# A change to a kernel

A Trainium2 kernel in raw Bass. Each change is traced through the code before it is run; then its result is given, and at the end why.

## The inputs

The reference program's inputs, by name, type and shape:

~~~text
x: float32 [2, 1024, 256]
ctx_768: float32 [2, 77, 192]
L0_attn_Wq: float32 [256, 256]
L0_attn_Wk: float32 [256, 256]
L0_attn_Wv: float32 [256, 256]
L0_attn_Wo: float32 [256, 256]
L0_attn_last_k_init: float32 [63, 16, 16]
L0_attn_last_v_init: float32 [63, 16, 16]
L0_xattn_w_q: float32 [256, 1024]
L0_xattn_w_k: float32 [192, 1024]
L0_xattn_w_v: float32 [192, 1024]
L0_xattn_w_out: float32 [1024, 256]
L0_xattn_b_out: float32 [256]
L0_ffn_shared_w1: float32 [256, 1024]
L0_ffn_shared_b1: float32 [1024]
L0_ffn_shared_w2: float32 [1024, 256]
L0_ffn_shared_b2: float32 [256]
L0_ffn_router_w: float32 [256, 8]
L0_ffn_router_b: float32 [8]
L0_ffn_exp_w1: float32 [8, 256, 1024]
L0_ffn_exp_b1: float32 [8, 1024]
L0_ffn_exp_w2: float32 [8, 1024, 256]
L0_ffn_exp_b2: float32 [8, 256]
~~~

## The kernel

This version passes the check below. Parts that the changes do not touch are left out, as marked.

~~~python
import numpy as np
import concourse.bass as bass
from concourse import mybir
from concourse.alu_op_type import AluOpType as ALU
ACT = mybir.ActivationFunctionType
AX = mybir.AxisListType
F32 = mybir.dt.float32
F32R = mybir.dt.float32r
BF16 = mybir.dt.bfloat16
I32 = mybir.dt.int32
U32 = mybir.dt.uint32
P = 128
# ... lines 13 to 15 left out
class Region:
    def __init__(self, nc, start, end):
        self.nc, self.at, self.end = nc, start, end
    def place(self, name, shape, dtype):
        size = int(np.prod(shape[1:])) * (2 if dtype == BF16 else 4)
        t = self.nc.alloc_sbuf_tensor_at(name, shape, dtype, offset=self.at)
        self.at += (size + 63) // 64 * 64
        assert self.at <= self.end, (name, self.at, self.end)
        return t
def sweep(eng, base, pairs, body, stages=3, beside=()):
    lag = stages // 2 * 2
    for k in range(lag):
        body(base + k, k % 2, [n <= k for n in range(stages)])
        if k < len(beside):
            beside[k]()
    with eng.Fori(lag // 2, pairs) as j:
        body(base + j * 2, 0, [True] * stages)
        body(base + j * 2 + 1, 1, [True] * stages)
    for k in range(stages - 1):
        body(base + pairs * 2 + k, k % 2, [n > k for n in range(stages)])
def decoder_layer(nc, x, ctx, wq, wk, wv, wo, last_k, last_v, xq, xk, xv, xo, xb,
                  sw1, sb1, sw2, sb2, rw, rb, ew1, eb1, ew2, eb2, out):
    B, L, D = x.shape
    TOK = B * L
    NT = TOK // P
    TB = L // P
    W1, H, DH = last_k.shape
    W = W1 + 1
    DC = D // P
    CK, CD = ctx.shape[1:]
    XA = xq.shape[1]
    XH = 16
    XD = XA // XH
    HP = XA // P
# ... lines 50 to 52 left out
    E, _, FF = ew1.shape
    KF = FF // P
    BLOCKS = (2 * TOK) // P + 2 * E
# ... lines 56 to 63 stand in the diff
    top = nc.sbuf_usable_end
    keep = Region(nc, base, base + 24 * 1024)
    X = keep.place("X", [P, NT, D], F32)
# ... lines 67 to 74 stand in the diff
    zeros = keep.place("zeros", [P, D], F32)
    shared_b1 = keep.place("shared_b1", [P, KF], F32)
    rb_all = keep.place("rb_all", [P, E], F32)
    r1 = keep.at
# ... lines 79 to 82 left out
    PLACES = 3
    WN = 2 * KF * D
# ... lines 85 to 91 stand in the diff
    b1_all = reg.place("b1_all", [P, 2, FF], F32)
    b2_all = reg.place("b2_all", [P, 2, D], F32)
    reg = Region(nc, r2, r3)
# ... lines 95 to 98 left out
    reg = Region(nc, r3, top)
# ... lines 100 to 108 left out
    xn = reg.place("xn", [P, D], F32)
# ... lines 110 to 116 left out
    V = [reg.place(f"V{i}", [P, H, HROW], F32) for i in range(2)]
# ... lines 118 to 126 left out
    reg = Region(nc, r1, r2)
# ... lines 128 to 134 left out
    reg = Region(nc, r3b, top)
    VZ = P + 2 * CK + P
    VB = reg.place("VB", [P, HP, B, VZ], F32)
    reg = Region(nc, r2, r3)
    xv_sb = reg.place("xv_sb", [P, 2, XA], F32)
    w4 = reg.place("w4", [P, 4, DC, D], F32)
    xq_sb = reg.place("xq_sb", [P, DC, XA], F32)
# ... lines 142 to 149 stand in the diff
    xt2l = reg.place("xt2l", [P, DC, P], F32R)
    negm2 = reg.place("negm2", [P, XH], F32)
    den2 = reg.place("den2", [P, 2, XH], F32)
    prob2 = [reg.place(f"prob2_{i}", [P, XH, CK], F32) for i in range(2)]
    pth = reg.place("pth", [P, FC, P], F32R)
    ptl = reg.place("ptl", [P, FC, P], F32R)
    x3t = reg.place("x3t", [P, DC, P], F32)
# ... lines 157 to 163 stand in the diff
    htl = reg.place("htl", [P, KF, GN], F32R)
    xf_sb = reg.place("xf_sb", [P, D], F32)
    fxh = reg.place("fxh", [P, DC, P], F32R)
# ... lines 167 to 193 stand in the diff
        return sems[name]
# ... lines 195 to 199 left out
    passed = sem("passed")
    def pass_waits(eng):
        eng.sem_inc(passed, 1)
    ld = {n: sem("ld_" + n) for n in ("x", "w4", "ctx", "last", "lastv", "xq", "xk", "xv", "xo",
# ... lines 204 to 208 left out
    p_pe, p_act, p_dve = sem("p_pe"), sem("p_act"), sem("p_dve")
    wo_padded = sem("wo_padded")
    ks_hi, ks_lo, ks_dup = sem("ks_hi"), sem("ks_lo"), sem("ks_dup")
    a_names = ("ln", "xn", "xT", "xh", "xl", "qkv", "hi", "lo", "v", "qT", "qE", "qO", "kT",
               "kA", "kD", "pA", "pD", "S", "max", "exp", "tr", "ev0", "ev1", "pv", "rc", "rd", "rT", "rS", "on", "oh",
               "ol", "op", "x1")
    a = {n: sem("a_" + n) for n in a_names}
# ... lines 216 to 225 stand in the diff
    f_x, f_st = sem("f_x"), sem("f_st")
    h_names = ("xT", "xh", "xl", "up", "act", "hh", "hl", "dn", "y")
    h = {n: sem("h_" + n) for n in h_names}
    ld_b, ld_b_pool = sem("ld_b"), sem("ld_b_pool")
    g_y = [sem(f"g_y{t}") for t in range(NT)]
    g_add, g_done = sem("g_add"), sem("g_done")
    credited = [*a.values(), *c.values(), *f.values(), *a_vp, f_st]
    C = CREDIT
    block_ctx = nc.Block()
    block = block_ctx.__enter__()
    CH_WT, CH_WO, CH_CT, CH_KI, CH_WQ, CH_K, CH_V, CH_A, CH_VW = 0, 2, 3, 4, 5, 7, 9, 11, 19
    CHUNKS = 25
    HALF = FL // 2
# ... lines 239 to 242 left out
    def _(sp):
# ... lines 244 to 261 left out
        def prev_values(t, k):
            sp.wait_ge(a["pv"], C + 8 * t - 8)
            pass_waits(sp)
            if k == 0:
                sp.wait_ge(made, 3)
                sp.wait_ge(v_made, 6)
                src = vinit[W:P, :, :]
            else:
                sp.wait_ge(a["v"], C + t)
                src = V[1 - k % 2][W:P, :, :]
            for n in range(2):
                half = vprev[k % 2][n * W:(n + 1) * W, n:H:2, :]
                sp.dma_start(half, src[:, n:H:2, :]).then_inc(a_vp[k % 2], 16)
        with sp.Fori(0, B) as b:
            prev_values(b * TB, 0)
            prev_values(b * TB + 1, 1)
            with sp.Fori(1, TB // 2) as j:
                prev_values(b * TB + j * 2, 2)
# ... lines 280 to 308 stand in the diff
        sp.wait_ge(f["xT"], C + 2)
# ... lines 310 to 320 stand in the diff
        for s in credited:
            pool.sem_inc(s, C)
        steps = 0
        def did(ins):
            nonlocal steps
            steps += 1
            ins.then_inc(made_steps, 1)
# ... lines 328 to 368 left out
        def inverse_deviation(st, s, t):
            pool.wait_ge(s, C + t * 4 + 3)
# ... lines 371 to 386 stand in the diff
            if on[3]:
                pool.wait_ge(c["rd"], C + i - 2)
                pr = prob2[1 - par][:, :, :]
# ... lines 390 to 403 stand in the diff
                pool.tensor_tensor(xt, xt, shared_b2[:, :], ALU.add).then_inc(c["b2"], 1)
            if on[0]:
# ... lines 406 to 453 stand in the diff
    BANKS = ((PQ[0][:, 0, :], 0, 6), (PQ[0][:, 1, :], 6, 12), (PQ[1][:, 0, :], 12, XH))
    cross_x = PQ[1][:, 1, 0:D]
    cross_t = (PQ[2][:, 0, :], PQ[2][:, 1, :], PQ[3][:, 0, :])
    TCH = ((0, 4), (4, 8), (8, FC))
    cross_o = PQ[3][:, 1, 0:D]
    cross_l = PQ[3][:, 1, 512 - E:512]
    cross_x3 = PQ[1][:, 1, D:2 * D]
    up = PQ[0]
# ... lines 462 to 491 left out
    def _(pe):
# ... lines 493 to 507 left out
        ps = begins(CH_WO)
# ... lines 509 to 514 left out
        ps = begins(CH_CT)
# ... lines 516 to 521 left out
        ps = begins(CH_KI)
# ... lines 523 to 536 left out
        for first, w_sb, s in ((CH_K, xk_sb, "xk"), (CH_V, xv_sb, "xv")):
# ... lines 538 to 559 left out
        for n, (b, c0) in enumerate(VW_CH):
            ps = begins(CH_VW + n)
            for ch in range(c0, min(c0 + 4, FC)):
                M = vw_rows(ch)
# ... lines 564 to 574 left out
        def self_attention(i, par, on, starts=0):
# ... lines 576 to 672 left out
        def cross(i, par, on):
# ... lines 674 to 684 left out
            if on[1]:
                pe.wait_ge(c["xn"], C + i)
                pe.wait_ge(c["xl"], C + i - 1)
                pe.wait_ge(c["x3"], C + i - 5)
# ... lines 689 to 691 left out
            if on[4]:
# ... lines 693 to 698 stand in the diff
                        M = vw_rows(n)
# ... lines 700 to 702 left out
            if on[5]:
                pe.wait_ge(c["xn3"], C + i - 4)
# ... lines 705 to 710 left out
            if on[3]:
                pe.wait_ge(c["nrm"], C + i - 2)
                flat = prob2[1 - par][:, :, :].rearrange("p h k -> p (h k)")
                for k, (c0, c1) in enumerate(TCH):
                    pe.wait_ge(c["pl"], C + (i - 4) * 3 + k + 1)
                    for n in range(c0, c1):
                        M = vw_rows(n)
                        last = pe.transpose(cross_t[k][0:M, (n - c0) * P:(n - c0 + 1) * P], flat[:, n * P:n * P + M], ident[:, :])
                    last.then_inc(c["pT"], 1)
            if on[5]:
# ... lines 721 to 729 stand in the diff
            pe.wait_ge(c["x3c"], C + NT)
# ... lines 731 to 772 left out
        def routed_down(e, i):
# ... lines 774 to 776 left out
            for k in range(KF):
                at = DC * FF + k * D
                last = split_product(pe, down_y, (hth[:, k, 0:P], htl[:, k, 0:P]),
                                     [wts[:, place, part, at:at + D] for part in range(2)], k == 0, k == KF - 1)
            last.then_inc(f["dn"], 1)
        def routed_turns(i):
            for n in range(2):
                pe.wait_ge(f["act"], C + i * 2 + n + 1)
# ... lines 785 to 817 stand in the diff
                routed_transposes(i + 1)
                routed_down(e, i - 1)
                routed_turns(i)
            begin = end
        routed_down(E - 1, begin - 1)
# ... lines 823 to 829 left out
    def _(act):
# ... lines 831 to 852 left out
        for first in (CH_K, CH_V):
            for ch in range(2):
                act.wait_ge(p_pe, first + ch + 1)
                for q in range(2):
                    for r in range(2):
                        half = slice(r * XD, (r + 1) * XD)
                        src = PQ[(first + ch) % 4][half, 0, q * B * CK:(q + 1) * B * CK].rearrange("p (b k) -> p b k", b=B)
# ... lines 860 to 865 left out
        for n in range(8):
            b, ch, half = n // 4, n // 2 % 2, n % 2
            act.wait_ge(p_pe, CH_A + n + 1)
            copy(Ah[:, b, ch, half * HALF:(half + 1) * HALF].rearrange("p (a n) -> p a n", a=2),
                 PQ[(CH_A + n) % 4][:, :, 0:HALF // 2]).then_inc(p_act, 1)
# ... lines 871 to 882 stand in the diff
        def self_attention(i, par, on, starts=0):
            keys = self_qkv[:, 0, :].rearrange("p (c n) -> p c n", c=4)
            for u in range(8):
                w = u - 2
                n, is_on, _ = unit(i, par, on, w)
# ... lines 888 to 931 left out
        def cross(i, par, on):
            if on[6]:
                act.wait_ge(c["xn3"], C + i - 5)
                copy(XN3[:, bass.ds(i - 6, 1), :].rearrange("p t d -> p (t d)"), XN3c[:, :]).then_inc(c["x3c"], 1)
            if on[2]:
                act.wait_ge(c["rd"], C + i - 2)
                act.wait_ge(c["pT"], C + (i - 3) * 3)
            for k, (ps, h0, h1) in enumerate(BANKS):
                if on[2]:
                    act.wait_ge(c["max"], C + (i - 2) * 3 + k + 1)
                    for h in range(h0, h1):
                        last = nc.scalar.activation(prob2[par][:, h, :], ps[:, (h - h0) * CK:(h - h0 + 1) * CK], ACT.Exp,
                                                    bias=negm2[:, h:h + 1], accum_out=den2[:, 0, h:h + 1])
                    last.then_inc(c["exp"], 1)
                if on[1] and k == 0:
                    act.wait_ge(c["xT"], C + i)
                    act.wait_ge(c["S"], C + (i - 1) * 3)
                    copy(xt2h[:, :, :], cross_x.rearrange("p (c n) -> p c n", c=DC)).then_inc(c["xh"], 1)
            if on[5]:
                act.wait_ge(c["x3T"], C + i - 4)
                copy(x3t[:, :, :], cross_x3.rearrange("p (c n) -> p c n", c=DC)).then_inc(c["x3"], 1)
            if on[3]:
                act.wait_ge(c["o"], C + i - 3)
                for k, (c0, c1) in enumerate(TCH):
                    act.wait_ge(c["pT"], C + (i - 3) * 3 + k + 1)
                    if k < 2:
                        last = copy(pth[:, c0:c1, :], cross_t[k].rearrange("p (a n) -> p a n", a=4))
                    else:
                        copy(pth[:, c0, :], cross_t[k][:, 0:P])
                        last = copy(pth[0:FLAST, c0 + 1, :], cross_t[k][0:FLAST, P:2 * P])
                    last.then_inc(c["ph"], 1)
# ... lines 963 to 971 left out
        def group_gelu(g):
            for pair, bank in enumerate(pair_banks):
                act.wait_ge(h["up"], 4 * g + pair + 1)
                for k in range(2):
                    half = bank[:, k * GN:(k + 1) * GN]
                    kf = 2 * pair + k
                    nc.scalar.activation(half, half, ACT.Gelu, bias=shared_b1[:, kf:kf + 1]).then_inc(h["act"], 1)
                if pair:
                    group_high(g, pair - 1)
# ... lines 981 to 990 stand in the diff
            act.wait_ge(f["add"], C + i * 2 + n + 1)
            act.wait_ge(f["hT"], C + i * 2)
            nc.scalar.activation(hact[:, n * 512:(n + 1) * 512], up[:, n, :], ACT.Gelu).then_inc(f["act"], 1)
# ... lines 994 to 1004 left out
        total = act.value_load(ends[0:1, E - 1:E], min_val=2 * E, max_val=BLOCKS)
# ... lines 1006 to 1017 left out
    def _(dve):
# ... lines 1019 to 1041 left out
        for first in (CH_K, CH_V):
            for ch in range(2):
                dve.wait_ge(p_pe, first + ch + 1)
                for q in range(2):
                    for r in range(2):
                        half = slice(r * XD, (r + 1) * XD)
                        src = PQ[(first + ch) % 4][half, 1, q * B * CK:(q + 1) * B * CK].rearrange("p (b k) -> p b k", b=B)
# ... lines 1049 to 1054 left out
        for n in range(8):
            b, ch, half = n // 4, n // 2 % 2, n % 2
            cols = slice(half * HALF, (half + 1) * HALF)
            dve.wait_ge(p_act, CH_A + n + 1)
# ... lines 1059 to 1066 stand in the diff
            else:
                less_high(VWl[:, b, c0, :], ps[:, 0, 0:D], VWh[:, b, c0, :])
                last = less_high(VWl[0:FLAST, b, c0 + 1, :], ps[0:FLAST, 0, D:2 * D], VWh[0:FLAST, b, c0 + 1, :])
            last.then_inc(p_dve, 1)
        def layer_norm_steps(o, tile, st, s, free):
            def moments(t):
                pass_waits(dve)
# ... lines 1074 to 1098 left out
        def self_attention(i, par, on, starts=0):
            keys = self_qkv[:, 1, :].rearrange("p (c n) -> p c n", c=4)
            for u in range(8):
# ... lines 1102 to 1116 left out
                    dve.tensor_tensor(o_sb[:, :, :], self_o, o_sb[:, :, :], ALU.mult).then_inc(a["on"], 1)
# ... lines 1118 to 1149 left out
                if on[2] and u == 6:
                    dve.wait_ge(a["op"], C + i - 1)
                    xt = tile_of(i - 2)
                    dve.tensor_tensor(xt, self_m[:, 0:D], xt, ALU.add).then_inc(a["x1"], 1)
                if on[0] and u == 7:
                    dve.wait_ge(a["kT"], C + i + 1)
                    dve.tensor_copy(kst[par][:, 4:8, W:KW], keys).then_inc(a["kD"], 1)
        dve.tensor_copy(before_of(kst[0]), twice(kinit[:, :, :])).then_inc(a_k0, 1)
# ... lines 1158 to 1163 stand in the diff
                    return
                dve.wait_ge(c["ph"], C + (i - 4) * 3 + k + 1)
                c0, c1 = TCH[k]
                if k < 2:
                    last = less_high(ptl[:, c0:c1, :], cross_t[k].rearrange("p (a n) -> p a n", a=4), pth[:, c0:c1, :])
# ... lines 1169 to 1172 left out
            def peak(k):
                if not on[2]:
                    return
                ps, h0, h1 = BANKS[k]
                dve.wait_ge(c["exp"], C + (i - 3) * 3 + k + 1)
# ... lines 1178 to 1193 stand in the diff
            if on[5]:
                dve.wait_ge(c["x3c"], C + i - 5)
                normalized3(i - 5).then_inc(c["xn3"], 1)
            if on[0]:
                moments(i)
                variance(i)
# ... lines 1200 to 1206 stand in the diff
                moments3(t)
                variance3(t)
            if on[2]:
                dve.wait_ge(c["exp"], C + (i - 1) * 3)
                dve.wait_ge(c["nrm"], C + i - 2)
                dve.reciprocal(den2[:, 1, :], den2[:, 0, :]).then_inc(c["rd"], 1)
            if on[0]:
# ... lines 1214 to 1295 stand in the diff
        def group_low(g, pair):
# ... lines 1297 to 1299 left out
        def group_rows(g):
            for m, bank in enumerate(tile_banks):
                t = GT * g + m
                dve.wait_ge(h["dn"], t + 1)
                dve.wait_ge(c["b2"], C + t + 1)
                dve.tensor_tensor(X[:, t, :], bank, X[:, t, :], ALU.add).then_inc(h["y"], 1)
# ... lines 1306 to 1322 stand in the diff
        def routed_rows(e, i):
            dve.wait_ge(f["dn"], C + i + 1)
            dve.wait_ge(f_st, i * 16 + C)
            dve.tensor_tensor(y_sb[:, :], down_y, b2_all[:, e % 2, :], ALU.add).then_inc(f["y"], 1)
        def routed(e, i, rows):
            for n in range(2):
                dve.wait_ge(f["up"], C + i * 2 + n + 1)
                dve.tensor_tensor(up[:, n, :], up[:, n, :], b1_all[:, e % 2, n * 512:(n + 1) * 512], ALU.add).then_inc(f["add"], 1)
# ... lines 1331 to 1395 left out
~~~

## The check

Each version is built for the chip and then run in the instruction-level simulator with its race detector on. The run must end, and the outputs must be finite and agree with the reference within bounds. A version can fail by a data race, a semaphore race, a deadlock, NaN or inf, wrong values, a read of memory that it has not written, or a refusal by the build. The simulator fills memory that was never written with NaN and refuses most reads of bytes that still belong to an earlier tile.

## Change 1, to the kernel above

~~~diff
--- before.py
+++ after.py
@@ -56,8 +56,9 @@
     HROW = 32
     HG = H * HROW // P
     KW = P + W
-    slot_x = nc.dram_tensor("slot_x", [(BLOCKS + 2) * P, D], F32, kind="Internal").ap()
-    slot_y = nc.dram_tensor("slot_y", [BLOCKS * P, D], F32, kind="Internal").ap()
+    CAP = TOK // P
+    SLOTS = E * CAP + 2
+    slots = nc.dram_tensor("slots", [SLOTS * P, D], F32, kind="Internal").ap()
     xf = x.rearrange("b l d -> (b l) d").rearrange("(t p) d -> p t d", p=P)
     of = out.rearrange("b l d -> (b l) d").rearrange("(t p) d -> p t d", p=P)
     base = (nc.sbuf_base + 63) // 64 * 64
@@ -67,8 +68,8 @@
     ident = keep.place("ident", [P, P], F32)
     identb = keep.place("identb", [P, P], BF16)
     window = keep.place("window", [P, 2 * KW], BF16)
-    ones = keep.place("ones", [P, P], F32)
-    before = keep.place("before", [P, P], F32)
+    ones = keep.place("ones", [P, P], BF16)
+    before = keep.place("before", [P, P], BF16)
     rw_sb = keep.place("rw_sb", [P, DC, E], F32)
     minus_half = keep.place("minus_half", [P, 1], F32)
     b_out = keep.place("b_out", [P, D], F32)
@@ -85,7 +86,7 @@
     GT = 2
     GN = GT * P
     GROUPS = NT // GT
-    FRONT = 5
+    FRONT = 4
     reg = Region(nc, r1, r3)
     raw = reg.place("raw", [P, WN], F32)
     wts = reg.place("wts", [P, PLACES, 2, WN], F32R)
@@ -142,8 +143,27 @@
     wo_pad = reg.place("wo_pad", [P, DC, H, HROW], F32)
     reg = Region(nc, r3, top)
     XN3 = reg.place("XN3", [P, NT, D], F32)
+    logits = reg.place("logits", [P, NT, E], F32)
+    best = reg.place("best", [P, NT, 8], F32)
+    dest = reg.place("dest", [P, NT, 2], I32)
+    gate = reg.place("gate", [P, NT, 2], F32)
+    besti = reg.place("besti", [P, 8], U32)
+    bestf = reg.place("bestf", [P, 2], F32)
+    hot = reg.place("hot", [P, 2, E], F32)
+    prod = reg.place("prod", [P, 2, E], F32)
+    slot8 = reg.place("slot8", [P, E], F32)
+    base8 = reg.place("base8", [P, E], F32)
+    iota8 = reg.place("iota8", [P, E], F32)
+    sel = reg.place("sel", [P, E], BF16)
+    cum = [reg.place(f"cum{i}", [P, E], BF16) for i in range(2)]
+    counts = [reg.place(f"counts{i}", [1, E], F32) for i in range(5)]
+    countsi = [reg.place(f"countsi{i}", [1, E], I32) for i in range(2)]
+    ends = reg.place("ends", [1, E], I32)
+    iotab = reg.place("iotab", [1, BLOCKS + 2], F32)
+    later = reg.place("later", [1, BLOCKS + 2, E], F32)
+    tablef = reg.place("tablef", [1, BLOCKS + 2], F32)
+    table = reg.place("table", [1, BLOCKS + 2], I32)
     r3c = reg.at
-    logits = reg.place("logits", [P, NT, E], F32)
     XN3c = reg.place("XN3c", [P, D], F32)
     xn2 = reg.place("xn2", [P, D], F32)
     xt2h = reg.place("xt2h", [P, DC, P], F32R)
@@ -157,7 +177,7 @@
     stats2 = reg.place("stats2", [P, 16], F32)
     stats3 = reg.place("stats3", [P, 16], F32)
     shared_b2 = reg.place("shared_b2", [P, D], F32)
-    reg = Region(nc, r3c + NT * E * 4, top)
+    reg = Region(nc, r3c, top)
     gxh = reg.place("gxh", [P, DC, GN], F32R)
     gxl = reg.place("gxl", [P, DC, GN], F32R)
     hth = reg.place("hth", [P, KF, GN], F32R)
@@ -167,27 +187,16 @@
     fxl = reg.place("fxl", [P, DC, P], F32R)
     hact = reg.place("hact", [P, FF], F32)
     y_sb = reg.place("y_sb", [P, D], F32)
-    e8 = [reg.place(f"e8_{i}", [P, NT, E], F32) for i in range(6)]
-    s16 = [reg.place(f"s16_{i}", [P, NT], F32) for i in range(4)]
-    run = [reg.place(f"run{i}", [P, NT, E], F32) for i in range(3)]
-    best = reg.place("best", [P, NT, 8], F32)
-    besti = reg.place("besti", [P, NT, 8], U32)
-    bestf = reg.place("bestf", [P, NT, 2], F32)
-    gate = reg.place("gate", [P, NT, 2], F32)
-    destf = reg.place("destf", [P, 2, NT], F32)
-    dest = reg.place("dest", [P, 2, NT], I32)
-    iota8 = reg.place("iota8", [P, E], F32)
-    counts = [reg.place(f"counts{i}", [P, E], F32) for i in range(4)]
-    countsi = [reg.place(f"countsi{i}", [P, E], I32) for i in range(2)]
-    ends = reg.place("ends", [1, E], I32)
+    e8 = [reg.place(f"e8_{i}", [P, NT, E], F32) for i in range(2)]
+    p2 = [reg.place(f"p2_{i}", [P, NT, 2], F32) for i in range(2)]
+    s16 = [reg.place(f"s16_{i}", [P, NT], F32) for i in range(3)]
     reg = Region(nc, r1 + 4 * WN + 8 * WN, r3)
     ya = reg.place("ya", [P, NT, D], F32)
     yb = reg.place("yb", [P, NT, D], F32)
     PQ = [nc.alloc_psum_tensor(f"PQ{i}", [P, 2, 512], F32) for i in range(4)]
-    RT_SHIFTED, RT_SEL = 2, 10
-    sel = e8[4][:, :, :]
-    rank_ps, total_ps = PQ[3][:, 1, 0:NT * E], PQ[3][:, 1, NT * E:2 * NT * E]
-    run0 = run[2][:, :, :]
+    GT_SHIFTED = 2
+    RT_COUNTED = 7 * NT - 2
+    rank_ps, total_ps = PQ[3][:, 1, 512 - 2 * E:512 - E], PQ[3][:, 1, 512 - 3 * E:512 - 2 * E]
     sems = {}
     def sem(name):
         sems[name] = nc.alloc_semaphore(name)
@@ -216,10 +225,13 @@
     a_vp = [sem("a_vp0"), sem("a_vp1")]
     a_k0 = sem("a_k0")
     c_names = ("ln", "xn", "xT", "xh", "xl", "S", "max", "exp", "rd", "nrm", "pT", "ph", "pl", "o",
-               "x2", "bo", "ln3", "xn3", "x3c", "x3T", "x3", "lg", "lgc", "wh", "wl", "b2")
+               "x2", "ln3", "xn3", "x3c", "x3T", "x3", "lg", "lgc", "wh", "wl", "b2",
+               "sel", "rk", "dst")
     c = {n: sem("c_" + n) for n in c_names}
     rt, rt_act, rt_pe, rt_idx, rt_done = (sem(n) for n in ("rt", "rt_act", "rt_pe", "rt_idx", "rt_done"))
-    ld_raw, ld_raw_pool, w_split = sem("ld_raw"), sem("ld_raw_pool"), sem("w_split")
+    gt, vw_biased = sem("gt"), sem("vw_biased")
+    ld_raw, ld_raw_w1, ld_raw_w2 = sem("ld_raw"), sem("ld_raw_w1"), sem("ld_raw_w2")
+    w_high, w1_split, w2_split = sem("w_high"), sem("w1_split"), sem("w2_split")
     zeroed, scattered, z_made = sem("zeroed"), sem("scattered"), sem("z_made")
     f_names = ("xT", "xh", "xl", "up", "add", "act", "hT", "hh", "hl", "dn", "y")
     f = {n: sem("f_" + n) for n in f_names}
@@ -280,29 +292,22 @@
                 prev_values(b * TB + j * 2 + 1, 3)
         sp.wait_ge(a["x1"], C + NT)
         sp.dma_start(shared_b2[:, :], sb2.rearrange("(o n) -> o n", o=1).broadcast_to([P, D])).then_inc(ld["biases"], 16)
-        sp.wait_ge(z_made, 1)
-        slot_tiles = slot_x.rearrange("(t p) d -> t p d", p=P)
-        with sp.Fori(0, BLOCKS + 2) as t:
-            sp.dma_start(slot_tiles[bass.ds(t, 1)].rearrange("t p d -> p (t d)"), zeros[:, :]).then_inc(zeroed, 16)
-        slot_out = slot_y.rearrange("(t p) d -> t p d", p=P)
-        with sp.Fori(2 * NT, BLOCKS) as t:
-            sp.dma_start(slot_out[bass.ds(t, 1)].rearrange("t p d -> p (t d)"), zeros[:, :]).then_inc(zeroed, 16)
-        def raw_weights(e):
-            sp.wait_ge(w_split, 2 * (e + 1))
-            sp.dma_start(raw[:, 0:DC * FF].rearrange("p (c f) -> p c f", c=DC),
-                         ew1[e].rearrange("(c p) f -> p c f", p=P)).then_inc(ld_raw, 16)
-            sp.dma_start(raw[:, DC * FF:].rearrange("p (c n) -> p c n", c=KF),
-                         ew2[e].rearrange("(c p) n -> p c n", p=P)).then_inc(ld_raw, 16)
-        raw_weights(0)
+        slot_tiles = slots.rearrange("(t p) d -> t p d", p=P)
+        sp.wait_ge(c["o"], C + NT)
         for e in range(2):
             sp.dma_start(b1_all[:, e, :], eb1[e].rearrange("(o n) -> o n", o=1).broadcast_to([P, FF])).then_inc(ld_b, 16)
             sp.dma_start(b2_all[:, e, :], eb2[e].rearrange("(o n) -> o n", o=1).broadcast_to([P, D])).then_inc(ld_b, 16)
-        raw_weights(1)
         sp.wait_ge(scattered, 16 * 2 * NT)
         sp.wait_ge(rt_done, 1)
         total = sp.value_load(ends[0:1, E - 1:E], min_val=2 * E, max_val=BLOCKS)
+        def place_of(i):
+            return sp.value_load(table[0:1, bass.ds(i, 1)], min_val=0, max_val=SLOTS - 1)
         def load_block(i):
-            sp.dma_start(xf_sb[:, :], slot_tiles[bass.ds(i, 1)].rearrange("t p d -> p (t d)")).then_inc(f_x, 16)
+            at = place_of(i)
+            sp.dma_start(xf_sb[:, :], slot_tiles[bass.ds(at, 1)].rearrange("t p d -> p (t d)")).then_inc(f_x, 16)
+        def store_block(i):
+            at = place_of(i)
+            sp.dma_start(slot_tiles[bass.ds(at, 1)].rearrange("t p d -> p (t d)"), y_sb[:, :]).then_inc(f_st, 16)
         load_block(0)
         sp.wait_ge(f["xT"], C + 1)
         load_block(1)
@@ -310,11 +315,11 @@
         load_block(2)
         with sp.Fori(1, total) as i:
             sp.wait_ge(f["xT"], C + i + 2)
-            sp.dma_start(xf_sb[:, :], slot_tiles[bass.ds(i + 2, 1)].rearrange("t p d -> p (t d)")).then_inc(f_x, 16)
+            load_block(i + 2)
             sp.wait_ge(f["y"], C + i)
-            sp.dma_start(slot_out[bass.ds(i - 1, 1)].rearrange("t p d -> p (t d)"), y_sb[:, :]).then_inc(f_st, 16)
+            store_block(i - 1)
         sp.wait_ge(f["y"], C + total)
-        sp.dma_start(slot_out[bass.ds(total - 1, 1)].rearrange("t p d -> p (t d)"), y_sb[:, :]).then_inc(f_st, 16)
+        store_block(total - 1)
         sp.wait_ge(g_done, 16 * NT)
     @block.gpsimd
     def _(pool):
@@ -371,16 +376,26 @@
             pool.tensor_tensor(st[:, 8:9], st[:, 7:8], minus_half[:, :], ALU.pow).then_inc(s, 1)
         with pool.Fori(0, NT) as t:
             inverse_deviation(stats, a["ln"], t)
-        def split_weights(g):
-            if g < 3:
-                pool.wait_ge(ld_raw, 32 * (g + 1))
+        pool.wait_ge(a["x1"], C + NT)
+        pool.iota(iota8[:, :], pattern=[[1, E]], base=0, channel_multiplier=0,
+                  allow_small_or_imprecise_dtypes=True).then_inc(rt_idx, 1)
+        pool.iota(base8[:, :], pattern=[[TOK, E]], base=0, channel_multiplier=0,
+                  allow_small_or_imprecise_dtypes=True).then_inc(rt_idx, 1)
+        pool.iota(iotab[:, :], pattern=[[1, BLOCKS + 2]], base=0, channel_multiplier=0,
+                  allow_small_or_imprecise_dtypes=True).then_inc(rt_idx, 1)
+        def split_half(place, half, highs, done):
+            cols = slice(0, DC * FF) if half == 0 else slice(DC * FF, WN)
+            high, low = wts[:, place, 0, cols], wts[:, place, 1, cols]
+            pool.tensor_copy(high, raw[:, cols]).then_inc(w_high, 1)
+            pool.wait_ge(w_high, highs)
+            pool.tensor_tensor(low, raw[:, cols], high.bitcast(F32), ALU.subtract).then_inc(done, 1)
+        def load_half(e, half):
+            if half == 0:
+                pool.dma_start(raw[:, 0:DC * FF].rearrange("p (c f) -> p c f", c=DC),
+                               ew1[e].rearrange("(c p) f -> p c f", p=P)).then_inc(ld_raw_w1, 16)
             else:
-                pool.wait_ge(ld_raw_pool, 32 * (g - 2))
-            place = 0 if g == 0 else 1 + (g - 1) % 2
-            high, low = wts[:, place, 0, :], wts[:, place, 1, :]
-            pool.tensor_copy(high, raw[:, :]).then_inc(w_split, 1)
-            pool.wait_ge(w_split, 2 * g + 1)
-            pool.tensor_tensor(low, raw[:, :], high.bitcast(F32), ALU.subtract).then_inc(w_split, 1)
+                pool.dma_start(raw[:, DC * FF:].rearrange("p (c n) -> p c n", c=KF),
+                               ew2[e].rearrange("(c p) n -> p c n", p=P)).then_inc(ld_raw_w2, 16)
         pool.wait_ge(a["x1"], C + NT)
         pool.wait_ge(ld_raw, 32)
         def cross(i, par, on):
@@ -390,14 +405,15 @@
                 pool.tensor_tensor(pr, pr, den2[:, 1, :].unsqueeze(2).broadcast_to([P, XH, CK]), ALU.mult).then_inc(c["nrm"], 1)
             if on[1]:
                 t = i - 1
-                pool.wait_ge(c["xn"], C + t + 1)
-                xt = X[:, bass.ds(t, 1), :].rearrange("p t d -> p (t d)")
-                pool.tensor_tensor(xt, xt, b_out[:, :], ALU.add).then_inc(c["bo"], 1)
                 part = bass.ds(t * (WN // NT), WN // NT)
                 high, low = wts[:, 0, 0, part], wts[:, 0, 1, part]
                 pool.tensor_copy(high, raw[:, part]).then_inc(c["wh"], 1)
                 pool.wait_ge(c["wh"], C + t + 1)
                 pool.tensor_tensor(low, raw[:, part], high.bitcast(F32), ALU.subtract).then_inc(c["wl"], 1)
+                if t == NT - 1:
+                    pool.wait_ge(c["wl"], C + NT)
+                    load_half(0, 0)
+                    load_half(0, 1)
             if on[5]:
                 pool.wait_ge(c["xn3"], C + i - 4)
                 xt = X[:, bass.ds(i - 5, 1), :].rearrange("p t d -> p (t d)")
@@ -406,48 +422,49 @@
                 inverse_deviation(stats2, c["ln"], i)
             if on[4]:
                 inverse_deviation(stats3, c["ln3"], i - 4)
+            if on[7]:
+                t = i - 7
+                pool.wait_ge(c["dst"], C + t + 1)
+                pool.wait_ge(c["x3c"], C + t + 1)
+                for k in range(2):
+                    pool.indirect_dma_start(slots, bass.IndirectOffsetOnAxis(dest[:, t, k:k + 1], 0),
+                                            XN3[:, t, :], None).then_inc(scattered, 16)
         pool.wait_ge(ld["biases"], 32)
-        sweep(pool, 0, NT // 2, cross, 7)
-        pool.wait_ge(c["wl"], C + NT)
-        pool.sem_inc(w_split, 2)
-        pool.wait_ge(c["x2"], C + NT)
-        pool.iota(iota8[:, :], pattern=[[1, E]], base=0, channel_multiplier=0,
-                  allow_small_or_imprecise_dtypes=True).then_inc(rt_idx, 1)
-        pool.wait_ge(zeroed, 16 * (BLOCKS + 2 + BLOCKS - 2 * NT))
-        pool.wait_ge(c["x3c"], C + NT)
-        pool.wait_ge(rt_done, 1)
-        split_weights(1)
-        for t in range(NT):
-            for k in range(2):
-                pool.indirect_dma_start(slot_x, bass.IndirectOffsetOnAxis(dest[:, k, t:t + 1], 0),
-                                        XN3[:, t, :], None).then_inc(scattered, 16)
-        split_weights(2)
-        def load_weights(e):
-            pool.wait_ge(w_split, 2 * (e + 1))
-            pool.dma_start(raw[:, 0:DC * FF].rearrange("p (c f) -> p c f", c=DC),
-                           ew1[e].rearrange("(c p) f -> p c f", p=P)).then_inc(ld_raw_pool, 16)
-            pool.dma_start(raw[:, DC * FF:].rearrange("p (c n) -> p c n", c=KF),
-                           ew2[e].rearrange("(c p) n -> p c n", p=P)).then_inc(ld_raw_pool, 16)
-        load_weights(2)
-        for e in range(1, E):
-            done = pool.value_load(ends[0:1, e - 1:e], min_val=2, max_val=BLOCKS)
-            pool.wait_ge(f["y"], done + C)
-            pass_waits(pool)
+        pool.wait_ge(zeroed, 16 * 10)
+        pool.wait_ge(rt_idx, 3)
+        for i in range(NT + 7):
+            cross(i, i % 2, [0 <= i - n < NT for n in range(8)])
+        pool.wait_ge(c["o"], C + NT)
+        for e in range(E):
+            place = 1 + e % 2
+            if e == 2:
+                pool.wait_ge(rt_done, 1)
+            if e >= 2:
+                gone = pool.value_load(ends[0:1, e - 2:e - 1], min_val=2, max_val=BLOCKS)
+                pool.wait_ge(f["up"], gone * 2 + C)
+                pass_waits(pool)
+            pool.wait_ge(ld_raw_w1, 16 * (e + 1))
+            split_half(place, 0, 2 * e + 1, w1_split)
             if e + 1 < E:
-                pool.dma_start(b1_all[:, (e + 1) % 2, :],
-                               eb1[e + 1].rearrange("(o n) -> o n", o=1).broadcast_to([P, FF])).then_inc(ld_b_pool, 16)
-                pool.dma_start(b2_all[:, (e + 1) % 2, :],
-                               eb2[e + 1].rearrange("(o n) -> o n", o=1).broadcast_to([P, D])).then_inc(ld_b_pool, 16)
-                split_weights(e + 2)
-            if e + 2 < E:
-                load_weights(e + 2)
+                pool.wait_ge(w1_split, e + 1)
+                load_half(e + 1, 0)
+            if e >= 2:
+                pool.wait_ge(f["y"], gone + C)
+                pass_waits(pool)
+                pool.dma_start(b1_all[:, e % 2, :], eb1[e].rearrange("(o n) -> o n", o=1).broadcast_to([P, FF])).then_inc(ld_b_pool, 16)
+                pool.dma_start(b2_all[:, e % 2, :], eb2[e].rearrange("(o n) -> o n", o=1).broadcast_to([P, D])).then_inc(ld_b_pool, 16)
+            pool.wait_ge(ld_raw_w2, 16 * (e + 1))
+            split_half(place, 1, 2 * e + 2, w2_split)
+            if e + 1 < E:
+                pool.wait_ge(w2_split, e + 1)
+                load_half(e + 1, 1)
         total = pool.value_load(ends[0:1, E - 1:E], min_val=2 * E, max_val=BLOCKS)
         pool.wait_ge(f_st, total * 16 + C)
         pass_waits(pool)
         for t in range(NT):
             for k, y in enumerate((ya, yb)):
-                pool.indirect_dma_start(y[:, t, :], None, slot_y,
-                                        bass.IndirectOffsetOnAxis(dest[:, k, t:t + 1], 0)).then_inc(g_y[t], 16)
+                pool.indirect_dma_start(y[:, t, :], None, slots,
+                                        bass.IndirectOffsetOnAxis(dest[:, t, k:k + 1], 0)).then_inc(g_y[t], 16)
     self_qkv, self_s, self_t = PQ[0], PQ[1], PQ[2]
     self_o = PQ[3][:, 0, :].rearrange("p (g n) -> p g n", g=HG)
     self_m = PQ[3][:, 1, :]
@@ -693,6 +710,7 @@
                 batch = bass.ds((i - 4) // TB, 1)
                 pe.wait_ge(c["x2"], C + i - 4)
                 pe.wait_ge(c["lgc"], C + i - 5)
+                pe.wait_ge(c["dst"], C + i - 6)
                 for k, (c0, c1) in enumerate(TCH):
                     pe.wait_ge(c["pl"], C + (i - 4) * 3 + k + 1)
                     for n in range(c0, c1):
@@ -721,9 +739,18 @@
                 pe.wait_ge(c["x3"], C + i - 4)
                 if on[4]:
                     pe.wait_ge(c["x2"], C + i - 3)
+                pe.wait_ge(c["lgc"], C + i - 5)
+                pe.wait_ge(c["dst"], C + i - 6)
                 for ch in range(DC):
                     last = pe.matmul(cross_l, x3t[:, ch, :], rw_sb[:, ch, :], start=ch == 0, stop=ch == 1)
                 last.then_inc(c["lg"], 1)
+            if on[6]:
+                pe.wait_ge(c["sel"], C + i - 5)
+                pe.wait_ge(c["dst"], C + i - 6)
+                if on[4]:
+                    pe.wait_ge(c["x2"], C + i - 3)
+                pe.matmul(rank_ps, before[:, :], sel[:, :], start=True, stop=False)
+                pe.matmul(rank_ps, ones[:, :], cum[par][:, :], start=False, stop=True).then_inc(c["rk"], 1)
         pe.wait_ge(ld["small"], 48)
         sweep(pe, 0, NT // 2, cross, 7)
         def group_transposes(g):
@@ -785,33 +812,33 @@
                 for k in range(4):
                     last = pe.transpose(down_t[:, n, k * P:(k + 1) * P], hact[:, (4 * n + k) * P:(4 * n + k + 1) * P], ident[:, :])
                 last.then_inc(f["hT"], 1)
-        pe.wait_ge(w_split, 2)
+        pe.wait_ge(c["wl"], C + NT)
         pe.wait_ge(c["x2"], C + NT)
-        pe.wait_ge(c["lgc"], C + NT)
         pe.wait_ge(c["x3c"], C + NT)
         group_transposes(0)
         for g in range(FRONT):
             group_up(g)
+            if g == 0:
+                pe.wait_ge(rt, RT_COUNTED)
+                pe.wait_ge(c["dst"], C + NT)
+                pe.matmul(total_ps, ones[:, :], cum[0][:, :], start=True, stop=True).then_inc(rt_pe, 1)
             if g + 1 < GROUPS:
                 group_transposes(g + 1)
             group_down(g)
-            if g == 0:
-                pe.wait_ge(rt, RT_SEL)
-                pe.matmul(rank_ps, before[:, :], sel.rearrange("p t e -> p (t e)"), start=True, stop=True).then_inc(rt_pe, 1)
-                pe.matmul(total_ps, ones[:, :], sel.rearrange("p t e -> p (t e)"), start=True, stop=True).then_inc(rt_pe, 1)
         pe.wait_ge(rt_done, 1)
         pe.wait_ge(h["y"], GT * FRONT)
         routed_transposes(0)
         begin = 0
         for e in range(E):
             end = pe.value_load(ends[0:1, e:e + 1], min_val=2 * (e + 1), max_val=BLOCKS)
-            pe.wait_ge(w_split, 2 * (e + 2))
+            pe.wait_ge(w1_split, e + 1)
             pe.wait_ge(f["xl"], C + begin + 1)
             routed_up(e)
             routed_transposes(begin + 1)
             if e:
                 routed_down(e - 1, begin - 1)
             routed_turns(begin)
+            pe.wait_ge(w2_split, e + 1)
             with pe.Fori(begin + 1, end) as i:
                 pe.wait_ge(f["xl"], C + i + 1)
                 routed_up(e)
@@ -871,12 +898,18 @@
         for n, (b, c0) in enumerate(VW_CH):
             act.wait_ge(p_pe, CH_VW + n + 1)
             ps = PQ[(CH_VW + n) % 4]
+            if c0 == 0:
+                act.wait_ge(vw_biased, b + 1)
             if c0 + 4 <= FC:
                 last = copy(VWh[:, b, c0:c0 + 4, :].rearrange("p (a c) d -> p a (c d)", a=2), ps[:, :, :])
             else:
                 copy(VWh[:, b, c0, :], ps[:, 0, 0:D])
                 last = copy(VWh[0:FLAST, b, c0 + 1, :], ps[0:FLAST, 0, D:2 * D])
             last.then_inc(p_act, 1)
+        act.wait_ge(z_made, 1)
+        for t in range(0, SLOTS, 13):
+            act.dma_start(slots[t * P:(t + 13) * P, :].rearrange("(t p) d -> p t d", p=P),
+                          zeros[:, :].unsqueeze(1).broadcast_to([P, 13, D])).then_inc(zeroed, 16)
         act.wait_ge(p_pe, CHUNKS)
         act.wait_ge(made, 3)
         act.wait_ge(v_made, 6)
@@ -981,10 +1014,12 @@
             group_high(g, 3)
         act.wait_ge(ld["biases"], 32)
         group(0)
-        act.wait_ge(rt, RT_SHIFTED)
-        nc.scalar.activation(e8[1][:, :, :], e8[0][:, :, :], ACT.Exp).then_inc(rt_act, 1)
         for g in range(FRONT):
             group_gelu(g)
+            if g == 0:
+                act.wait_ge(gt, GT_SHIFTED)
+                nc.scalar.activation(e8[1][:, :, :], e8[0][:, :, :], ACT.Exp).then_inc(rt_act, 1)
+                nc.scalar.activation(p2[1][:, :, :], p2[0][:, :, :], ACT.Exp).then_inc(rt_act, 1)
             if g + 1 < GROUPS:
                 group(g + 1)
         def routed_gelu(i, n):
@@ -1059,8 +1094,12 @@
             less_high(Al[:, b, ch, cols].rearrange("p (a n) -> p a n", a=2), PQ[(CH_A + n) % 4][:, :, 0:HALF // 2],
                       Ah[:, b, ch, cols].rearrange("p (a n) -> p a n", a=2)).then_inc(p_dve, 1)
         for n, (b, c0) in enumerate(VW_CH):
+            ps = PQ[(CH_VW + n) % 4]
+            if c0 == 0:
+                dve.wait_ge(ld["small"], 48)
+                dve.wait_ge(p_pe, CH_VW + n + 1)
+                dve.tensor_tensor(ps[0:CK, 0, 0:D], ps[0:CK, 0, 0:D], b_out[0:CK, :], ALU.add).then_inc(vw_biased, 1)
             dve.wait_ge(p_act, CH_VW + n + 1)
-            ps = PQ[(CH_VW + n) % 4]
             if c0 + 4 <= FC:
                 last = less_high(VWl[:, b, c0:c0 + 4, :].rearrange("p (a c) d -> p a (c d)", a=2), ps[:, :, :],
                                  VWh[:, b, c0:c0 + 4, :].rearrange("p (a c) d -> p a (c d)", a=2))
@@ -1158,6 +1197,12 @@
         sweep_self_attention(dve, self_attention)
         dve.wait_ge(a["x1"], C + NT)
         dve.wait_ge(ld["small"], 48)
+        done = 0
+        def route(ins):
+            nonlocal done
+            done += 1
+            ins.then_inc(rt, 1)
+            return done
         def cross(i, par, on):
             def low(k):
                 if not on[4]:
@@ -1178,16 +1223,46 @@
                 dve.wait_ge(c["S"], C + (i - 2) * 3 + k + 1)
                 dve.tensor_reduce(negm2[:, h0:h1], ps[:, 0:(h1 - h0) * CK].rearrange("p (h k) -> p h k", k=CK),
                                   AX.X, ALU.max, negate=True).then_inc(c["max"], 1)
+            if on[7]:
+                dve.wait_ge(c["rk"], C + i - 6)
+                n_slot = route(dve.tensor_tensor(slot8[:, :], rank_ps, base8[:, :], ALU.add))
             if on[6]:
-                dve.wait_ge(c["lg"], C + i - 5)
-                dve.tensor_tensor(logits[:, bass.ds(i - 6, 1), :].rearrange("p t e -> p (t e)"), cross_l, rb_all[:, :],
-                                  ALU.add).then_inc(c["lgc"], 1)
+                t = i - 6
+                dve.wait_ge(c["lg"], C + t + 1)
+                dve.tensor_tensor(logits[:, t, :], cross_l, rb_all[:, :], ALU.add).then_inc(c["lgc"], 1)
             low(0)
+            if on[7]:
+                dve.wait_ge(rt, n_slot)
+                n_prod = route(dve.tensor_tensor(prod[:, :, :], hot[:, :, :], slot8[:, :].unsqueeze(1).broadcast_to([P, 2, E]), ALU.mult))
+            if on[6]:
+                dve.wait_ge(c["lgc"], C + t + 1)
+                n_best = route(dve.max(best[:, t, :], logits[:, t, :]))
             low(1)
+            if on[7]:
+                dve.wait_ge(rt, n_prod)
+                with nc.allow_low_precision(reason="slot numbers are whole and small"):
+                    dve.tensor_reduce(dest[:, i - 7, :], prod[:, :, :], AX.X, ALU.add).then_inc(c["dst"], 1)
+            if on[6]:
+                dve.wait_ge(rt, n_best)
+                n_index = route(dve.max_index(besti[:, :], best[:, t, :], logits[:, t, :]))
             peak(0)
+            if on[6]:
+                dve.wait_ge(rt, n_index)
+                n_float = route(dve.tensor_copy(bestf[:, :], besti[:, 0:2]))
             low(2)
+            if on[6]:
+                dve.wait_ge(rt, n_float)
+                n_hot = route(dve.tensor_tensor(hot[:, :, :], iota8[:, :].unsqueeze(1).broadcast_to([P, 2, E]),
+                                                bestf[:, :].unsqueeze(2).broadcast_to([P, 2, E]), ALU.is_equal))
             peak(1)
+            if on[6]:
+                dve.wait_ge(rt, n_hot)
+                dve.tensor_tensor(sel[:, :], hot[:, 0, :], hot[:, 1, :], ALU.add).then_inc(c["sel"], 1)
             peak(2)
+            if on[6]:
+                dve.wait_ge(c["sel"], C + t + 1)
+                counted = route(dve.tensor_tensor(cum[(t + 1) % 2][:, :], cum[t % 2][:, :], sel[:, :], ALU.add))
+                assert t < NT - 1 or counted == RT_COUNTED
             if on[1]:
                 dve.wait_ge(c["xh"], C + i)
                 less_high(xt2l[:, :, :], cross_x.rearrange("p (c n) -> p c n", c=DC), xt2h[:, :, :]).then_inc(c["xl"], 1)
@@ -1200,7 +1275,6 @@
             if on[4]:
                 t = i - 4
                 dve.wait_ge(c["o"], C + t + 1)
-                dve.wait_ge(c["bo"], C + t + 1)
                 xt = tile_of(t)
                 dve.tensor_tensor(xt, cross_o, xt, ALU.add).then_inc(c["x2"], 1)
                 dve.wait_ge(c["x2"], C + t + 1)
@@ -1214,82 +1288,54 @@
                 normalized(i).then_inc(c["xn"], 1)
         moments, variance, normalized = layer_norm_steps(xn2[:, :], tile_of, stats2, c["ln"], c["xT"])
         moments3, variance3, normalized3 = layer_norm_steps(XN3c[:, :], tile_of, stats3, c["ln3"], c["x3T"])
-        sweep(dve, 0, NT // 2, cross, 7)
-        done = 0
-        def route(ins):
-            nonlocal done
-            done += 1
-            ins.then_inc(rt, 1)
-            dve.wait_ge(rt, done)
-        def over_experts(m):
-            return m.unsqueeze(2).broadcast_to([P, NT, E])
-        shifted, expd, hot0, hot1, sel_, dest8 = (m[:, :, :] for m in e8)
-        peak, total, rtotal = (m[:, :] for m in s16[0:3])
-        def choices():
-            dve.wait_ge(c["lgc"], C + NT)
-            dve.wait_ge(c["x3c"], C + NT)
-            route(dve.tensor_reduce(peak, logits[:, :, :], AX.X, ALU.max))
-            route(dve.tensor_tensor(shifted, logits[:, :, :], over_experts(peak), ALU.subtract))
-            assert done == RT_SHIFTED
-            dve.wait_ge(rt_act, 1)
-            route(dve.tensor_reduce(total, expd, AX.X, ALU.add))
-            route(dve.reciprocal(rtotal, total))
-            route(dve.tensor_tensor(shifted, expd, over_experts(rtotal), ALU.mult))
-            for t in range(NT):
-                last = dve.max(best[:, t, :], shifted[:, t, :])
-            route(last)
-            for t in range(NT):
-                last = dve.max_index(besti[:, t, :], best[:, t, :], shifted[:, t, :])
-            route(last)
-            route(dve.tensor_copy(bestf[:, :, :], besti[:, :, 0:2]))
-            dve.wait_ge(rt_idx, 1)
-            every = iota8[:, :].unsqueeze(1).broadcast_to([P, NT, E])
-            dve.tensor_tensor(hot0, every, bestf[:, :, 0:1].broadcast_to([P, NT, E]), ALU.is_equal)
-            route(dve.tensor_tensor(hot1, every, bestf[:, :, 1:2].broadcast_to([P, NT, E]), ALU.is_equal))
-            route(dve.tensor_tensor(sel_, hot0, hot1, ALU.add))
-            assert done == RT_SEL
-        def ranks():
-            dve.wait_ge(rt_pe, 2)
-            tot3 = total_ps.rearrange("p (t e) -> p t e", e=E)
-            dve.tensor_copy(run[0][:, :, :], tot3)
-            dve.tensor_copy(run0, tot3)
-            route(dve.tensor_copy(dest8, rank_ps.rearrange("p (t e) -> p t e", e=E)))
-        end = None
-        def slots_of_pairs():
-            nonlocal end
-            src, span = 0, 1
-            while span < NT:
-                dve.tensor_copy(run[1 - src][:, 0:span, :], run[src][:, 0:span, :])
-                route(dve.tensor_tensor(run[1 - src][:, span:NT, :], run[src][:, span:NT, :], run[src][:, 0:NT - span, :], ALU.add))
-                src, span = 1 - src, span * 2
-            count = run[src][:, NT - 1, :]
-            route(dve.tensor_scalar(counts[0][:, :], count, float(P - 1), None, ALU.add))
-            route(dve.tensor_copy(countsi[0][:, :], counts[0][:, :]))
-            route(dve.tensor_scalar(countsi[1][:, :], countsi[0][:, :], P.bit_length() - 1, None, ALU.arith_shift_right))
-            route(dve.tensor_copy(counts[3][:, :], countsi[1][:, :]))
-            route(dve.tensor_scalar(counts[3][:, :], counts[3][:, :], 2.0, None, ALU.max))
-            route(dve.tensor_copy(counts[0][:, :], counts[3][:, :]))
+        dve.memset(cum[0][:, :], 0.0)
+        dve.wait_ge(rt_idx, 3)
+        for i in range(NT + 7):
+            cross(i, i % 2, [0 <= i - n < NT for n in range(8)])
+        shifted, expd = (m[:, :, :] for m in e8)
+        total, rtotal, gtotal = (m[:, :] for m in s16)
+        first = best[:, :, 0:1]
+        def gates_shifted():
+            dve.tensor_tensor(shifted, logits[:, :, :], first.broadcast_to([P, NT, E]), ALU.subtract).then_inc(gt, 1)
+            dve.tensor_tensor(p2[0][:, :, :], best[:, :, 0:2], first.broadcast_to([P, NT, 2]), ALU.subtract).then_inc(gt, 1)
+        def gates():
+            gated = GT_SHIFTED
+            def step(ins):
+                nonlocal gated
+                gated += 1
+                ins.then_inc(gt, 1)
+                dve.wait_ge(gt, gated)
+            dve.wait_ge(rt_act, 2)
+            step(dve.tensor_reduce(total, expd, AX.X, ALU.add))
+            step(dve.reciprocal(rtotal, total))
+            step(dve.tensor_tensor(gate[:, :, :], p2[1][:, :, :], rtotal.unsqueeze(2).broadcast_to([P, NT, 2]), ALU.mult))
+            step(dve.tensor_tensor(gtotal, gate[:, :, 0], gate[:, :, 1], ALU.add))
+            step(dve.tensor_scalar(gtotal, gtotal, 1e-9, None, ALU.add))
+            step(dve.reciprocal(rtotal, gtotal))
+            step(dve.tensor_tensor(gate[:, :, :], gate[:, :, :], rtotal.unsqueeze(2).broadcast_to([P, NT, 2]), ALU.mult))
+        def blocks_of_experts():
+            def step(ins):
+                dve.wait_ge(rt, route(ins))
+            dve.wait_ge(rt_pe, 1)
+            step(dve.tensor_scalar(counts[0][:, :], total_ps[0:1, :], float(P - 1), None, ALU.add))
+            step(dve.tensor_copy(countsi[0][:, :], counts[0][:, :]))
+            step(dve.tensor_scalar(countsi[1][:, :], countsi[0][:, :], P.bit_length() - 1, None, ALU.arith_shift_right))
+            step(dve.tensor_copy(counts[3][:, :], countsi[1][:, :]))
+            step(dve.tensor_scalar(counts[3][:, :], counts[3][:, :], 2.0, None, ALU.max))
+            dve.tensor_scalar(counts[4][:, :], counts[3][:, :], -1.0, float(CAP), ALU.mult, ALU.add)
+            step(dve.tensor_copy(counts[0][:, :], counts[3][:, :]))
             at, span = 0, 1
             while span < E:
                 dve.tensor_copy(counts[1 - at][:, 0:span], counts[at][:, 0:span])
-                route(dve.tensor_tensor(counts[1 - at][:, span:E], counts[at][:, span:E], counts[at][:, 0:E - span], ALU.add))
+                step(dve.tensor_tensor(counts[1 - at][:, span:E], counts[at][:, span:E], counts[at][:, 0:E - span], ALU.add))
                 at, span = 1 - at, span * 2
-            end, first = counts[at][:, :], counts[2][:, :]
-            route(dve.tensor_tensor(first, end, counts[3][:, :], ALU.subtract))
-            route(dve.tensor_scalar(first, first, float(P), None, ALU.mult))
-            route(dve.tensor_tensor(run0, run[src][:, :, :], run0, ALU.subtract))
-            route(dve.tensor_tensor(dest8, run0, dest8, ALU.add))
-            route(dve.tensor_tensor(dest8, dest8, first.unsqueeze(1).broadcast_to([P, NT, E]), ALU.add))
-            for k, hot in enumerate((hot0, hot1)):
-                route(dve.tensor_tensor(hot, hot, dest8, ALU.mult))
-                route(dve.tensor_reduce(destf[:, k, :], hot, AX.X, ALU.add))
-            route(dve.tensor_copy(dest[:, :, :], destf[:, :, :]))
-            dve.tensor_copy(ends[0:1, :], end[0:1, :]).then_inc(rt_done, 1)
-        def tables():
-            route(dve.tensor_tensor(total, best[:, :, 0], best[:, :, 1], ALU.add))
-            route(dve.tensor_scalar(total, total, 1e-9, None, ALU.add))
-            route(dve.reciprocal(rtotal, total))
-            route(dve.tensor_tensor(gate[:, :, :], best[:, :, 0:2], rtotal.unsqueeze(2).broadcast_to([P, NT, 2]), ALU.mult))
+            end = counts[at][:, :]
+            over = [1, BLOCKS + 2, E]
+            dve.tensor_copy(ends[:, :], end)
+            step(dve.tensor_tensor(later[:, :, :], iotab[:, :].unsqueeze(2).broadcast_to(over), end.unsqueeze(1).broadcast_to(over), ALU.is_ge))
+            step(dve.tensor_tensor(later[:, :, :], later[:, :, :], counts[4][:, :].unsqueeze(1).broadcast_to(over), ALU.mult))
+            step(dve.tensor_reduce(tablef[:, :], later[:, :, :], AX.X, ALU.add))
+            dve.tensor_tensor(table[:, :], tablef[:, :], iotab[:, :], ALU.add).then_inc(rt_done, 1)
         def split_group(g):
             dve.wait_ge(h["xh"], g + 1)
             less_high(gxl[:, :, :].rearrange("p c n -> p (c n)"), group_x, gxh[:, :, :].rearrange("p c n -> p (c n)")).then_inc(h["xl"], 1)
@@ -1306,17 +1352,16 @@
         split_group(0)
         for g in range(FRONT):
             if g == 0:
-                choices()
-            if g == 1:
-                ranks()
-                slots_of_pairs()
+                gates_shifted()
             for pair in range(4):
                 group_low(g, pair)
             if g + 1 < GROUPS:
                 split_group(g + 1)
+            if g == 0:
+                blocks_of_experts()
             group_rows(g)
             if g == 1:
-                tables()
+                gates()
         def routed_split(i):
             dve.wait_ge(f["xh"], C + i + 1)
             less_high(fxl[:, :, :], ffn_x.rearrange("p (c n) -> p c n", c=DC), fxh[:, :, :]).then_inc(f["xl"], 1)
~~~

### Trace

1. The diff, in order.
- DRAM: `slot_x`, `slot_y` become `slots` with `SLOTS = E * CAP + 2` tiles.
- `ones`, `before` go to BF16; `FRONT` goes from 5 to 4.
- Routing tiles move ahead of `r3c`; the FFN region restarts at `r3c`; `e8`, `s16` shrink.
- `rank_ps`, `total_ps` take columns 496:504 and 488:496 of `PQ[3]` bank 1.
- Semaphores: `sel`, `rk`, `dst`, `gt`, `vw_biased`, `w_high`, `w1_split`, `w2_split`, `ld_raw_w1`, `ld_raw_w2` added; `bo`, `w_split`, `ld_raw_pool` removed.
- SP: zeroing and raw weight loads removed; `table` lookup for load and store.
- Pool: iotas, half-weight splits, scatters inside `cross`, loads of `raw`.
- PE: rank matmuls in `cross`, new `lgc`/`dst` waits, total matmul at g=0.
- ACT: ten zeroing DMAs, `vw_biased` wait, two Exp.
- DVE: `b_out` added into VW, per-tile routing, block table.

2. Sizes. The code's widths give NT=16, E=8, D=256, FF=1024, so CAP=16, SLOTS=130, BLOCKS=48. `range(0, SLOTS, 13)` makes 10 DMAs, which matches `16 * 10`, and 10*13=130 covers every tile.

3. Space behind `r3`. Tiles added before `r3c` beyond XN3 and logits come to about 4288 bytes (`later` 1600, `best` 512, the rest rounded to 64). The FFN side is then 16384+512+4288=21184, plus 28672 through `y_sb`, plus 1024+256+192 = 51328. The old one was 16896+28672+6912=52480. The cross side, with CK=77 as the FLAST slicing suggests, ends near 47.7K. Both are under the old maximum. Relative to `r3c`, the overlap of cross and FFN tiles is as before, with `e8` beyond `shared_b2`.

4. Can the early iotas hit live self-attention tiles? Pool waits `a["x1"], C + NT`, the last self-attention result, before them; the DVE memset of `cum[0]` sits behind the same wait.

5. Routing counts. Tile t uses `on[6]` at i=t+6 with 5 `route` calls; `on[7]` uses 2. At i=21 the total is 16*5+15*2=110, and `RT_COUNTED = 7*NT-2` is 110. The assert holds.

6. `cum` parity. PE at i reads `cum[par]`, par=i%2=t%2; DVE reads `cum[t % 2]` and writes the other. First trip, t=0: `cum[0]` is the memset. Does PE see it? DVE's chained `rt` waits (`n_best` to `n_hot`) precede `sel`, and the queue is strict FIFO. For t=8, the write of `cum[0]` at t=7 carries a `rt` increment that waits at t=8 exceed before `sel`. Write after read: DVE overwrites `cum[(t+1)%2]`, last read by rank(t-1), behind `c["rk"], C + i - 6` = C+t. Last trip t=15 writes `cum[0]`, the one the total matmul reads.

7. `hot`, `prod`, `slot8`. At i, `prod` reads the previous tile's `hot`, and `n_prod` is waited before `hot` is rewritten. `sel` is rewritten only after `rk` for t-1. `besti` and `bestf` each have a wait before use. The variable `t` is i-6 until after the `cum` line; the `on[4]` assignment comes later.

8. Bank 1 of `PQ[3]` holds cross_o, cross_l and rank. Could PE write while DVE reads? PE `on[4]` at i waits x2 C+i-4, lgc C+i-5, dst C+i-6: the preceding x2, logits(i-6) and slot(i-7) reads. `on[5]` adds x2 C+i-3. Rank(i-6) follows; DVE at i+1 reads logits(i-5) only after `rk` C+i-5, which is rank(i-6). At i=20 and 21 `on[4]` is off and x2 is already complete by i=19's `on[5]` wait. The `start` bits: each group is closed before the next opens on PE, and rank's two matmuls are adjacent, so clearing the bank's bits (the Trainium skill, PSUM) harms none.

9. Does that order form a cycle? DVE at i needs rk(i-7) and lg(i-6), both from PE i-1; its dst comes after low(1), needing ph(i-4), which comes from PE and ACT i-1. PE i then proceeds, and DVE's x2 needs o from it. Sel(i-6) precedes x2 and feeds PE's last step. No cycle.

10. Group phase banks are left out. PE starts `group_transposes(0)` and `group_up(0)` without lgc, while DVE may still read rank(15). Is bank 1 theirs? In the old order total was read by `ranks()` while `group_up(1)` and `group_transposes(2)` were free to run, and was written while DVE could read the tile banks in `group_rows(0)`. Either use would have collided, so the passing version implies that this bank is apart. The total matmul waits RT_COUNTED and dst C+NT.

11. Folding `b_out`. DVE adds it to rows 0:CK of chunk 0, which are head 0's keys, for each batch. Head 0's normalized probabilities sum to 1, so it enters once. ACT waits `vw_biased`, DVE's low part waits `p_act`. `b_out`'s own load is left out; `small` at 48 would be three DMAs, with rw, rb and b_out fitting.

12. Slots. `base8` is e*2048; rank plus base is below 16384, exact in fp32, and the reduction to I32 is inside `allow_low_precision`. BF16 holds counts to 16 exactly, with fp32 accumulation. The two destinations of a token lie in different experts, and the tokens of one expert have different ranks, so no duplicate rows.

13. Table. blocks_e=max(ceil,2); `counts[4]` is 16-blocks. The scan with spans 1, 2, 4 ends in `counts[1]`; `counts[3]`, `counts[4]` stay intact. Entry i is i plus the sum over ended experts of 16-blocks_e. At i=total it is 128, at total+1 it is 129: zeroed tiles, within max_val. The index i+2 reaches at most 49 of 50. `ends` is written before steps leading to `rt_done`.

14. One buffer for x and y. Store of block i-1 waits `f["y"]`, which needs its load. Loads ahead touch other tiles. Scatters wait `zeroed` 160, loads wait `scattered`, gathers wait all `f_st`.

15. Weights. `load_half(0,*)` follows `c["wl"]` C+NT, so raw is free. For e=0, w_high reaches 1 and 2; in general 2e+1, 2e+2. Raw halves reload after `w1_split`/`w2_split` e+1. Place 1+e%2 is reused at e=2 after `up` of expert 0 (2 per block) for W1, and after `y` for W2 and biases. PE waits w1_split e+1 before `routed_up`, w2_split e+1 before the loop holding `routed_down(e,...)`. Does pool at e waiting y of e-2 block PE? The last down of e-2 follows `routed_up(e-1)`, whose W1 is already split. No cycle. Writes to places 1 and 2 follow `c["o"]` C+NT.

16. Gates. ACT waits gt 2 after `group_gelu(0)`; DVE raises both at g=0 first. Exp(best-first)/total, renormalized with 1e-9, equals the former. `blocks_of_experts` waits `rt_pe` after split_group(1), whose PE source comes after the total matmul. No cycle.

17. Remaining: hidden construction of BF16 `before` and the tail groups after FRONT=4 are left out, so nothing is concluded there.

18. No fault follows from the printed lines. The riskiest access is the rank matmul in the bank shared with cross_o and cross_l; `pe.wait_ge(c["dst"], C + i - 6)` and `pe.wait_ge(c["x2"], C + i - 3)` with DVE's `rk` wait close it. The forecast is a pass, with remaining doubt in unseen bank maps and loads.

Verdict before the run: it passes the check (chance of passing: 73 in 100).

### Result

The version passed the check. It also gave the right result on a Trainium2 chip.

## Why change 1 passed

A near version failed with a data race:

~~~text
RaceCondition: Single-core race (core 0)
READ(ends_137) without proper synchronization with prior op WRITE(ends_137) which is DVE instruction #972, but this READ is only synchronized with DVE instructions through #950.
Prior Instruction I-10149 : DVE TensorCopy wait:S[rt]>=121 out=[dt.int32@ends_137_set:[[8, 1], [1, 8]]] in=[dt.float32@counts1_131_set:[[8, 1], [1, 8]]] 
Current Instruction I-882 :  PL TensorLoad out=[R[Pool_tmp_load_ends_137_881]] in=[dt.int32@ends_137_set:[[8, 1], [1, 1]]] 
~~~

From that version to this one (the hunks that bear on the fault; 6 others are left out):

~~~diff
--- before.py
+++ after.py
@@ -440,4 +438,6 @@
         for e in range(E):
             place = 1 + e % 2
+            if e == 2:
+                pool.wait_ge(rt_done, 1)
             if e >= 2:
                 gone = pool.value_load(ends[0:1, e - 2:e - 1], min_val=2, max_val=BLOCKS)
~~~

The easiest place to break is Pool's early read of `ends`. Weight splits for experts 0 and 1 need no routing result, so Pool reaches `ends[0:1, e - 2:e - 1]` at `e == 2` without having met the routing end. The line that keeps it right is `pool.wait_ge(rt_done, 1)` under `if e == 2:`.

The near version lacks that line. Its message names the pair: DVE's `TensorCopy` into `ends_137`, instruction #972, and Pool's `TensorLoad`, synchronized with DVE only through #950. The writer is `dve.tensor_copy(ends[:, :], end)`. Its wait of 121 recounts: 110 at `RT_COUNTED`, 2 for the last tile's `slot8` and `prod`, 9 steps of block counting.

The rule comes from the message and the code: a read on another engine needs a wait that covers the write. Here `rt_done` is incremented by the later `table` instruction on the same queue, which the Trainium skill calls strict FIFO for VectorE, and the detector accepted it. One wait also covers Pool's later loads, since `ends` is written once. The kernel before the change had `pool.wait_ge(rt_done, 1)` ahead of its scatters.

Sharing `slots` also holds: each store follows its block's load through `f["y"]`, and gathers wait for every `f_st`.

The trace in hindsight. The forecast was right, but the trace never tests the Pool read of `ends` that broke in the near version. Step 15 uses `gone` for W1, W2 and biases without quoting `pool.wait_ge(rt_done, 1)`, and step 13 notes only the write order on DVE. Steps 6, 8 and 9 close the shared-bank and `cum` risks soundly. Recounted: 51328 bytes against 52480, 110 at `RT_COUNTED`, 130 slots, table index at most 49. Step 10 inferred the bank map from the passing kernel, step 3 took CK=77 as a guess, and step 11 guessed which loads make up `small`; the passing run shows no fault at these places but does not confirm each guess. The hidden construction of BF16 `before` (step 17) gave right results too.

To carry over. When a change moves or removes the wait that guarded a control value such as `ends`, check each engine's first `value_load` of it for a wait on that engine that covers the write.
